# A change to a kernel

A Trainium2 kernel in raw Bass. Each change is traced through the code before it is run; then its result is given, and at the end why.

## The inputs

The reference program's inputs, by name, type and shape:

~~~text
x: float32 [1250, 1024]
src: int32 [21250]
dst: int32 [21250]
edge_weight: float32 [21250]
L0_gnn_bias: float32 [1024]
L1_gnn_rms_w: float32 [1024]
L1_gnn_W_down: float32 [1024, 256]
L1_gnn_Wl: float32 [256, 256]
L1_gnn_Wr: float32 [256, 256]
L1_gnn_att: float32 [4, 64]
L1_gnn_W_up: float32 [256, 1024]
L2_gnn_W: float32 [1024, 1024]
L2_gnn_b: float32 [1024]
L3_gnn_W_self0: float32 [1024, 1024]
L3_gnn_W_neigh0: float32 [1024, 1024]
L3_gnn_b0: float32 [1024]
L3_gnn_W_self1: float32 [1024, 1024]
L3_gnn_W_neigh1: float32 [1024, 1024]
L3_gnn_b1: float32 [1024]
~~~

## The kernel

This version passes the check below. Parts that the changes do not touch are left out, as marked.

~~~python
from contextlib import ExitStack
import concourse.bass as bass
from concourse import mybir
DT = mybir.dt
F32, F32R, I32 = DT.float32, DT.float32r, DT.int32
ALU = mybir.AluOpType
ACT = mybir.ActivationFunctionType
AX = mybir.AxisListType
P = 128
NODES, EDGES = 1250, 21250
FEAT, HID, HEADS = 1024, 256, 4
HEAD_DIM = HID // HEADS
BLOCKS = -(-NODES // P)
ROWS = BLOCKS * P
KB = FEAT // P
HALF = 512
PART = P // 2
QUAD = HALF // P
PAIR = 2 * P
SUB = 55
SUBS = -(-NODES // SUB)
SUB_TILES = 8
WINDOW = SUB_TILES * P
GROUP = 32
ROW_GROUPS = 6
FINE = 8
ROW_FINES = GROUP // FINE * ROW_GROUPS
ROW_EDGES = GROUP * ROW_GROUPS
ROUNDS = -(-P * ROW_EDGES // WINDOW)
EDGES_HELD = (ROUNDS + 1) * WINDOW + P * ROW_EDGES
CELL = 11
CELL_VIEW = 2 * P
CELL_COLS = CELL * BLOCKS
BATCH = 4
BATCHES = -(-NODES // (CELL * BATCH))
CELLS = BATCH * BATCHES
WEIGHT_BATCHES = -(-FEAT // (CELL * BATCH))
CELL_ROUNDS = -(-P * ROW_EDGES // CELL_VIEW)
FIELDS = 3
KH = HID // P
QUADS = SUB_TILES // QUAD
FAR_EDGE = 32768.0
NO_NODE = 4 * ROWS
EPS = 1e-5
RMS_EPS = 1e-6
SLOPE = 0.2
BOUND = 40.0
BIG_ROOT = 2.0 ** 50
class Memory:
    def __init__(self, nc, ctx, stage):
        self.nc, self.ctx, self.stage, self.named, self.gathered = nc, ctx, stage, [], []
    def sb(self, name, shape, dtype=F32, side=None):
        return self.ctx.enter_context(self.nc.sbuf_tensor(f"{self.stage}_{name}", shape, dtype, side=side))
    def ps(self, name, shape):
        return self.ctx.enter_context(self.nc.psum_tensor(f"{self.stage}_{name}", shape, F32))
    def sem(self, name):
        self.named.append(self.ctx.enter_context(self.nc.semaphore(f"{self.stage}_{name}")))
        return self.named[-1]
    def sems(self, name, n=2):
        return [self.sem(f"{name}{i}") for i in range(n)]
    def block(self, gpsimd_works=False):
        self.ctx.callback(self.clear)
        return self.ctx.enter_context(self.nc.Block(no_gpsimd_drain=not gpsimd_works))
    def clear(self):
        numbers = sorted(sem.num for sem in self.named)
        ends = [n for n in numbers if n + 1 not in numbers]
        if self.gathered:
            low = min(sem.num for sem in self.gathered)
            self.nc.gpsimd.dma_reset(range(low, low + len(self.gathered)))
        for first, last in zip([n for n in numbers if n - 1 not in numbers], ends):
            self.nc.gpsimd.sem_clear(range(first, last + 1))
        self.nc.all_engine_barrier(sem_only=True)
def setup(nc, io, g, edge_fields):
    with ExitStack() as ctx:
        m = Memory(nc, ctx, "setup")
        iota_i = m.sb("iota_i", [P, ROWS], I32)
        row_i = m.sb("row_i", [P, 1], I32)
        node_i = m.sb("node_i", [P, SUBS], I32)
        start_i = m.sb("start_i", [P, ROW_FINES], I32)
        row = m.sb("row", [P, 1])
        lower = m.sb("lower", [P, 1])
        held_row = m.sb("held_row", [P, 2])
        att = m.sb("att", [P, KH])
        dst_held = m.sb("dst_held", [P, ROW_FINES, FINE], I32)
        spans = m.sb("spans", [P, 2, ROW_GROUPS])
        starts = m.sb("starts", [P, 2, ROW_GROUPS])
        fine_spans = m.sb("fine_spans", [P, 2, ROW_FINES])
        fine_starts = m.sb("fine_starts", [P, 2, ROW_FINES])
        cell_nodes = m.sb("cell_nodes", [P, 2, CELLS])
        cell_hit = m.sb("cell_hit", [P, 2, CELLS, ROW_GROUPS])
        sub_nodes = m.sb("sub_nodes", [P, 2, SUBS])
        sub_hit = m.sb("sub_hit", [P, 2, SUBS, ROW_FINES])
        found = [m.sb(f"found{n}", [P, P]) for n in range(3)]
        most = [m.sb(f"most{n}", [P, 1]) for n in range(3)]
        cell_first = m.sb("cell_first", [P, 1])
        cell_span = m.sb("cell_span", [P, 1])
        edge_limits = m.sb("edge_limits", [1, 2 * SUBS])
        rounds = m.sb("rounds", [1, 2])
        found_t = [m.ps(f"found_t{n}", [P, P]) for n in range(3)]
        most_t = [m.ps(f"most_t{n}", [1, P]) for n in range(2)]
        ranges_loaded, att_loaded, made, ident_step = (
            m.sem(n) for n in "ranges_loaded att_loaded made ident_step".split())
        found_ready, found_turned, most_ready, most_turned = (
            m.sem(n) for n in "found_ready found_turned most_ready most_turned".split())
        one_ready, row_made, fields_landed = m.sem("one_ready"), m.sem("row_made"), m.sem("fields_landed")
        m.gathered = [fields_landed]
        block = m.block(gpsimd_works=True)
        @block.sync
        def _(sp):
            sp.dma_start(dst_held[:, :, :].rearrange("p g n -> p (g n)"), io["dst_by_row"])\
                .then_inc(ranges_loaded, 16)
            sp.dma_start(att[:, :], io["att_cols"]).then_inc(att_loaded, 16)
        @block.gpsimd
        def _(pool):
            pool.iota(iota_i[:, :], pattern=[[1, ROWS]], base=0, channel_multiplier=0).then_inc(made, 1)
            pool.iota(row_i[:, :], pattern=[[0, 1]], base=0, channel_multiplier=1).then_inc(made, 1)
            pool.iota(node_i[:, :], pattern=[[SUB, SUBS]], base=0, channel_multiplier=1).then_inc(made, 1)
            pool.iota(start_i[:, :], pattern=[[FINE, ROW_FINES]], base=0, channel_multiplier=ROW_EDGES)\
                .then_inc(made, 1)
            pool.memset(g["ident"][:, :], 0.0).then_inc(ident_step, 1)
            pool.wait_ge(ident_step, 1)
            pool.affine_select(out=g["ident"][:, :], in_=g["ident"][:, :], compare_op=ALU.not_equal,
                               fill=1.0, base=0, pattern=[[-1, P]], channel_multiplier=1).then_inc(made, 1)
            pool.wait_ge(row_made, 1)
            gather_fields(nc, g, edge_fields, fields_landed)
            pool.wait_ge(fields_landed, 16)
        @block.scalar
        def _(act):
            act.wait_ge(one_ready, 1)
            for part in range(2):
                nc.scalar.activation(g["counts_t"][:, part * BLOCKS // 2:(part + 1) * BLOCKS // 2, :],
                                     g["one"][:, :].unsqueeze(2).to_broadcast([P, BLOCKS // 2, ROWS]), ACT.Copy,
                                     scale=0.0)
            for part in range(2):
                clear_weights(nc, g, part)
        @block.vector
        def _(dve):
            nc.vector.memset(g["one"][:, :], 1.0).then_inc(one_ready, 1)
            nc.vector.memset(g["eps"][:, :], EPS)
            nc.vector.memset(g["rms_eps"][:, :], RMS_EPS)
            nc.vector.memset(g["att_rows"][:, :, :], 0.0)
            for n in range(3):
                nc.vector.memset(found[n][:, :], 0.0)
            dve.wait_ge(made, 5)
            nc.vector.tensor_copy(g["iota"][:, :], iota_i[:, :])
            nc.vector.tensor_copy(row[:, :], row_i[:, :])
            nc.vector.tensor_copy(fine_starts[:, 0, :], start_i[:, :])
            nc.vector.tensor_copy(starts[:, 0, :],
                                  start_i[:, :].rearrange("p (r f) -> p r f", f=GROUP // FINE)[:, :, 0])
            nc.vector.tensor_copy(cell_nodes[:, 0, :],
# ... lines 151 to 257 left out
def gather_fields(nc, g, edge_fields, landed):
    nc.gpsimd.indirect_dma_start(g["fields"][:, :, :].rearrange("g e f -> g (e f)"), None,
                                 edge_fields.rearrange("(r n) f -> r (n f)", n=GROUP),
                                 bass.IndirectOffsetOnAxis(g["cell_row"][0:CELLS, :], 0)).then_inc(landed, 16)
def clear_weights(nc, g, part):
    span = slice(part * WEIGHT_BATCHES // 2, (part + 1) * WEIGHT_BATCHES // 2)
    return nc.scalar.activation(g["weights_held"][0:CELL_COLS, span, :],
                                g["one"][0:CELL_COLS, :].unsqueeze(2)
                                .to_broadcast([CELL_COLS, WEIGHT_BATCHES // 2, BATCH * P]), ACT.Copy, scale=0.0)
def load_table(nc, g, function):
    nc.scalar.activation(g["table_loaded"][:, :], g["one"][:, :], function)
def build_graph(nc, g, edge_fields, wt_d, w_hi, w_lo, xt_first, xt_d):
    COUNT_LAG, FILL = 1, 8
# ... lines 271 to 312 left out
            def load_weights(k):
                sp.dma_start(w_lo[:, k, :].bitcast(F32), wt_d[k * P:(k + 1) * P, 0:FEAT]).then_inc(raw_ready[k], 16)
# ... lines 315 to 366 left out
            def add_counts(b):
                nodes = slice(b * BATCH * CELL, (b + 1) * BATCH * CELL)
                held = g["counts_t"][:, :, nodes]
                dve.wait_ge(counted, b + 1)
                nc.vector.tensor_tensor(held, count_ps[b % 2][:, :].rearrange("p (n a) -> p a n", a=BLOCKS),
                                        held.bitcast(F32), ALU.add).then_inc(added, 1)
            def add_weights(b):
                held = g["weights_held"][0:CELL_COLS, b, :]
                dve.wait_ge(cells_done, b + 1)
                nc.vector.tensor_tensor(held, weight_ps[b % 2][:, :], held, ALU.add).then_inc(weight_out, 1)
# ... lines 377 to 410 left out
            def split_weights(k):
                act.wait_ge(raw_ready[k], 16)
                nc.scalar.activation(w_hi[:, k, :], w_lo[:, k, :].bitcast(F32), ACT.Copy)
# ... lines 414 to 417 left out
                    if high_at[k] == b:
                        split_weights(k)
            act.wait_ge(rooted, 1)
            nc.scalar.activation(g["root"][:, :], g["degree"][:, :], ACT.Sqrt, bias=g["one"][:, :])\
                .then_inc(rooted, 1)
        @block.tensor
        def _(pe):
            for n, (held, made) in enumerate(((key, key_made), (part, part_made))):
                pe.wait_ge(made, 1)
                for t in range(2):
                    nc.tensor.transpose(turn_ps[0][:, (2 * n + t) * CELLS:(2 * n + t + 1) * CELLS],
                                        held[:, t * P:(t + 1) * P], g["ident"][0:CELLS, 0:CELLS])\
                        .then_inc(fields_turned, 1)
            for t in range(2):
                nc.tensor.transpose(turn_ps[1][:, t * CELLS:(t + 1) * CELLS], weight[:, t * P:(t + 1) * P],
                                    g["ident"][0:CELLS, 0:CELLS]).then_inc(weight_turned, 1)
            def add_cells(b):
                s = b % 2
                pe.wait_ge(src_ready, b + 1)
                pe.wait_ge(key_ready, b + 1)
                if b >= 2:
                    pe.wait_ge(added, b - 1)
                for c in range(BATCH):
                    for t in range(2):
                        last = nc.tensor.matmul(count_ps[s][:, c * CELL_COLS:(c + 1) * CELL_COLS],
                                                src_hot[s][:, 2 * c + t, :], key_hot[s][:, 2 * c + t, :],
                                                start=(t == 0), stop=(t == 1))
                last.then_inc(counted, 1)
                if b < WEIGHT_BATCHES:
                    pe.wait_ge(weighted_ready, b + 1)
                    if b >= 2:
                        pe.wait_ge(weight_out, b - 1)
                    for c in range(BATCH):
                        for t in range(2):
                            last = nc.tensor.matmul(weight_ps[s][:, c * P:(c + 1) * P],
                                                    key_hot[s][:, 2 * c + t, :].bitcast(F32),
                                                    src_weight[s][:, 2 * c + t, :], start=(t == 0), stop=(t == 1))
                    last.then_inc(cells_done, 1)
                else:
                    pe.wait_ge(counted, b + 1)
                    pe.sem_inc(cells_done, 1)
            def add_degrees(j):
                pe.wait_ge(added, whole_at[j])
                for a in range(BLOCKS):
                    last = nc.tensor.matmul(degree_ps[:, j, :], g["counts_t"][:, a, j * P:(j + 1) * P], ones[:, :],
                                            start=(a == 0), stop=(a == BLOCKS - 1))
                last.then_inc(degrees_summed, 1)
            def fill(n):
                for _ in range(n):
                    nc.tensor.matmul(turn_ps[1][:, 0:PAIR], picked(g, 0, 2), picked(g, 0, 4), start=True, stop=True)
            pe.wait_ge(weight_kept, 1)
            for b in range(BATCHES + 1):
                if b < BATCHES:
                    add_cells(b)
                if WEIGHT_BATCHES <= b < BATCHES:
                    fill(FILL)
                for j in range(BLOCKS):
                    if whole_at[j] + COUNT_LAG + 1 == b:
                        add_degrees(j)
            for j in range(BLOCKS):
                if whole_at[j] + COUNT_LAG + 1 > BATCHES:
                    add_degrees(j)
            fill(2 * FILL)
def picked(g, first, end):
    return g["pick"][:, first:end, :].rearrange("p x n -> p (x n)")
def rows(dram, tile):
    return dram[bass.ds(tile * P, P), :]
class WeightSplit:
    def __init__(self, m, name, dram, width, blocks=KB, scale=None):
        self.dram, self.width, self.blocks, self.scale = dram, width, blocks, scale
        self.slots = blocks
        self.hi = m.sb(f"{name}_hi", [P, blocks, width], F32R)
        self.lo = m.sb(f"{name}_lo", [P, blocks, width], F32R)
        self.raw = m.sb(f"{name}_raw", [P, self.slots, width])
        self.raw_ready = m.sems(f"{name}_raw_ready", self.slots)
        self.raw_free = m.sem(f"{name}_raw_free")
        self.hi_ready = m.sem(f"{name}_hi_ready")
    def load(self, sp):
        for k in range(self.blocks):
            if k >= self.slots:
                sp.wait_ge(self.raw_free, k - self.slots + 1)
            sp.dma_start(self.raw[:, k % self.slots, :], self.dram[k * P:(k + 1) * P, :])\
                .then_inc(self.raw_ready[k % self.slots], 16)
    def high(self, act, nc, blocks=None):
        for k in blocks or range(self.blocks):
            act.wait_ge(self.raw_ready[k % self.slots], 16 * (k // self.slots + 1))
            scale = 1.0 if self.scale is None else self.scale[:, k:k + 1]
            nc.scalar.activation(self.hi[:, k, :], self.raw[:, k % self.slots, :], ACT.Copy, scale=scale)\
                .then_inc(self.hi_ready, 1)
    def low(self, dve, nc):
        for k in range(self.blocks):
            dve.wait_ge(self.hi_ready, k + 1)
            scale = 1.0 if self.scale is None else self.scale[:, k:k + 1]
            nc.vector.scalar_tensor_tensor(out=self.lo[:, k, :], in0=self.raw[:, k % self.slots, :], scalar=scale,
                                           in1=self.hi[:, k, :].bitcast(F32), op0=ALU.mult,
                                           op1=ALU.subtract).then_inc(self.raw_free, 1)
    def wait(self, pe, k):
        pe.wait_ge(self.raw_free, k + 1)
def product(nc, out, hi, lo, split, width=FEAT):
    step = min(width, HALF)
    for k in range(split.blocks):
        split.wait(nc.tensor, k)
        for t, (x, w) in enumerate(((hi, split.hi), (hi, split.lo), (lo, split.hi))):
            for a in range(0, width, step):
                last = nc.tensor.matmul(out[:, a:a + step], x[:, k, :], w[:, k, a:a + step],
                                        start=(k == 0 and t == 0),
                                        stop=(k == split.blocks - 1 and t == 2))
    return last
class Norm:
    def __init__(self, m):
        self.stats = m.sb("ln_stats", [P, 2, 6])
        self.mean_var = m.sb("ln_mean_var", [P, 2])
        self.rstd = m.sb("ln_rstd", [P, 1])
        self.var_ready, self.std_ready = m.sem("ln_var_ready"), m.sem("ln_std_ready")
    def root(self, act, nc, g, n):
        act.wait_ge(self.var_ready, n)
        nc.scalar.activation(self.rstd[:, :], self.mean_var[:, 1:2], ACT.Sqrt, bias=g["eps"][:, :])\
            .then_inc(self.std_ready, 1)
    def program(self, dve, nc, out, x, n):
        for h in range(2):
            nc.vector.bn_stats(self.stats[:, h, :], x[:, h * HALF:(h + 1) * HALF])
        dve.drain()
        nc.vector.bn_aggr(self.mean_var[:, :], self.stats[:, :, :]).then_inc(self.var_ready, 1)
        dve.wait_ge(self.std_ready, n)
        nc.vector.reciprocal(self.rstd[:, :], self.rstd[:, :])
        dve.drain()
        return nc.vector.tensor_scalar(out, x, self.mean_var[:, 0:1], self.rstd[:, :], ALU.subtract,
                                       ALU.mult)
def front_stage(nc, g, io, w_hi, w_lo, xt_first, x1_d, xl_d, xr_d, loop_d, best, summed, first_src, dst_wide):
    EARLY, CLEAR, LAST_FILL = BLOCKS - 3, 4, 48
    LAST_ROW, OWN_ROWS = (BLOCKS - 1) * P, 56
    with ExitStack() as ctx:
        m = Memory(nc, ctx, "front")
        rms_w = m.sb("rms_w", [P, KB])
        w = WeightSplit(m, "down", io["L1_gnn_W_down"], HID, scale=rms_w)
        left = WeightSplit(m, "left", io["L1_gnn_Wl"], HID, blocks=KH)
        right = WeightSplit(m, "right", io["L1_gnn_Wr"], HID, blocks=KH)
        bias = m.sb("bias", [P, FEAT])
        x = m.sb("x", [P, 2, FEAT])
        y = m.sb("y", [P, 2, FEAT])
        xt_hi = [m.sb(f"xt_hi{u}", [P, KB, P], F32R) for u in range(2)]
        xt_lo = [m.sb(f"xt_lo{u}", [P, KB, P], F32R) for u in range(2)]
        xt = [xt_first, m.sb("xt1", [P, KB, P])]
        yt_hi = m.sb("yt_hi", [P, KB, P], F32R)
        yt_lo = m.sb("yt_lo", [P, KB, P], F32R)
        square = m.sb("square", [P, FEAT])
        rms = m.sb("rms", [P, 2, 2])
        down = m.sb("down", [P, HID])
        xl = m.sb("xl", [P, 2, HID])
        xr = [m.sb(f"xr_{part}", [P, 2, HID], F32R) for part in ("hi", "lo")]
        att_row = m.sb("att_row", [P, HID])
        loop_sum = m.sb("loop_sum", [P, HID])
        loop_score = m.sb("loop_score", [P, 2, HEADS])
        dt_hi = m.sb("dt_hi", [P, KH, P], F32R)
        dt_lo = m.sb("dt_lo", [P, KH, P], F32R)
        norm = Norm(m)
        y_ps = m.ps("y_ps", [P, FEAT])
        yt_ps = m.ps("yt_ps", [P, KB * P])
        down_ps = m.ps("down_ps", [P, HID])
        dt_ps = m.ps("dt_ps", [P, HID])
        xl_ps = m.ps("xl_ps", [P, HID])
        xr_ps = m.ps("xr_ps", [P, HID])
        names = "rms_ready bias_ready w_lo_ready xt_hi_ready xt_lo_ready multiplied y_ps_free bias_added normed turned " \
                "squared yt_hi_ready yt_lo_ready down_whole down_ready down_turned dt_hi_ready dt_lo_ready " \
                "xl_whole xl_ready xr_hi_ready xr_lo_ready xr_ready xr_whole att_ready best_clear first_loaded last_scored"
        s = {n: m.sem(n) for n in names.split()}
        x_ready, xt_ready, y_stored = m.sems("x_ready"), m.sems("xt_ready"), m.sems("y_stored")
        xl_stored, xr_stored = m.sems("xl_stored"), m.sems("xr_stored")
        block = m.block()
        def own_messages(engine, first, end, heads):
            for h in heads:
                own_xl = bass.AP(xl_d.tensor, first * SUB * HID + h * HEAD_DIM,
                                 [[HID, OWN_ROWS], [SUB * HID, end - first], [1, HEAD_DIM]])
                engine.dma_start(summed[0:OWN_ROWS, first:end, h, 0:HEAD_DIM], own_xl).then_inc(g["own_loaded"], 16)
        def own_scores(engine, first, end, nodes=PART):
            for t in range(2):
                scores = bass.AP(loop_d.tensor, first * SUB * HEADS + t * KH,
                                 [[HEADS, nodes], [SUB * HEADS, end - first], [1, KH]])
                engine.dma_start(best[t * PART:t * PART + nodes, first:end, :], scores)\
                    .then_inc(g["own_loaded"], 16)
        def last_scores(engine, t):
            for j in range(LAST_ROW // SUB, SUBS):
                first = max(j * SUB, LAST_ROW)
                end = min(j * SUB + PART, first + 16 * ((ROWS - first) // 16))
                engine.dma_start(best[t * PART + first - j * SUB:t * PART + end - j * SUB, j, :],
                                 loop_score[first - LAST_ROW:end - LAST_ROW, (BLOCKS - 1) % 2, t * KH:(t + 1) * KH])\
                    .then_inc(s["last_scored"], 16)
        def messages_stored(engine, tiles):
            for u in range(2):
                engine.wait_ge(xl_stored[u], 16 * ((tiles + 1 - u) // 2))
        def scores_stored(engine, tiles):
            for u in range(2):
                engine.wait_ge(xr_stored[u], 48 * ((tiles + 1 - u) // 2))
        @block.sync
        def _(sp):
            def load_turned(tile):
                u = tile % 2
                if tile >= 2:
                    sp.wait_ge(s["xt_lo_ready"], tile - 1)
                sp.dma_start(xt[u][:, :, :].rearrange("p b n -> p (b n)"), rows(io["x_t"], tile))\
                    .then_inc(xt_ready[u], 16)
            def load_plain(tile):
                u = tile % 2
                if tile >= 2:
                    sp.wait_ge(s["y_ps_free"], tile - 1)
                sp.dma_start(x[:, u, :], rows(io["x"], tile)).then_inc(x_ready[u], 16)
            def store_normed(tile):
                u = tile % 2
                sp.wait_ge(s["normed"], tile + 1)
                sp.dma_start(rows(x1_d, tile), y[:, u, :]).then_inc(y_stored[u], 16)
            def store_heads(tile):
                u = tile % 2
                sp.wait_ge(s["xl_ready"], tile + 1)
                sp.dma_start(rows(xl_d, tile), xl[:, u, :]).then_inc(xl_stored[u], 16)
                sp.wait_ge(s["xr_lo_ready"], tile + 1)
                for d, part in zip(xr_d, xr):
                    sp.dma_start(rows(d, tile), part[:, u, :].bitcast(F32)).then_inc(xr_stored[u], 16)
                sp.wait_ge(s["xr_whole"], tile + 1)
                if tile < BLOCKS - 1:
                    sp.dma_start(rows(loop_d, tile), loop_score[:, u, :]).then_inc(xr_stored[u], 16)
                else:
                    last_scores(sp, 0)
            load_turned(1)
            load_plain(0)
            sp.dma_start(bias[:, :], io["L0_gnn_bias"].partition_broadcast(P)).then_inc(s["bias_ready"], 16)
            sp.dma_start(rms_w[:, :], io["rms_cols"]).then_inc(s["rms_ready"], 16)
            w.load(sp)
            load_plain(1)
            left.load(sp)
            right.load(sp)
            sp.dma_start(att_row[:, :], io["L1_gnn_att"].partition_broadcast(P)).then_inc(s["att_ready"], 16)
            first_edge = sp.value_load(g["edge_first"][0:1, 0:1], min_val=0, max_val=P * ROW_EDGES - FINE)
            window = bass.ds(first_edge, WINDOW)
            sp.dma_start(first_src[:, :], io["src_held"][window].rearrange("(p t) -> p t", p=P))\
                .then_inc(s["first_loaded"], 16)
            sp.dma_start(dst_wide[:, :], io["dst_held"][window].partition_broadcast(P)).then_inc(s["first_loaded"], 16)
            for tile in range(BLOCKS):
                if tile + 2 < BLOCKS:
                    load_turned(tile + 2)
                    load_plain(tile + 2)
                if tile == EARLY + 2:
                    sp.wait_ge(s["best_clear"], 1)
                    messages_stored(sp, EARLY)
                    scores_stored(sp, EARLY)
                    own_messages(sp, 0, EARLY * P // SUB, range(HEADS))
                    own_scores(sp, 0, EARLY * P // SUB)
                store_normed(tile)
                if tile >= 2:
                    store_heads(tile - 2)
            for tile in range(BLOCKS - 2, BLOCKS):
                store_heads(tile)
            messages_stored(sp, BLOCKS)
            own_messages(sp, EARLY * P // SUB, SUBS, range(HEADS // 2))
            scores_stored(sp, BLOCKS - 1)
            sp.wait_ge(xr_stored[(BLOCKS - 1) % 2], 48 * (BLOCKS // 2) - 16)
            sp.wait_ge(s["last_scored"], 2 * 16 * (SUBS - LAST_ROW // SUB))
            sp.wait_ge(s["first_loaded"], 32)
            for u in range(2):
                sp.wait_ge(y_stored[u], 16 * (BLOCKS // 2))
        @block.tensor
        def _(pe):
# ... lines 679 to 704 left out
            def multiply_turned(tile):
                pe.wait_ge(s["yt_lo_ready"], tile + 1)
                pe.wait_ge(s["down_ready"], tile)
                product(nc, down_ps, yt_hi, yt_lo, w, width=HID).then_inc(s["down_whole"], 1)
            def turn_down(tile):
                pe.wait_ge(s["down_ready"], tile + 1)
                pe.wait_ge(s["dt_lo_ready"], tile)
                for k in range(KH):
                    last = nc.tensor.transpose(dt_ps[:, k * P:(k + 1) * P], down[:, k * P:(k + 1) * P],
                                               g["ident"][:, :])
                last.then_inc(s["down_turned"], 1)
            def multiply_down(tile):
                pe.wait_ge(s["dt_lo_ready"], tile + 1)
                pe.wait_ge(s["xr_ready"], tile)
                product(nc, xl_ps, dt_hi, dt_lo, left, width=HID)
                product(nc, xr_ps, dt_hi, dt_lo, right, width=HID).then_inc(s["xl_whole"], 1)
# ... lines 721 to 737 left out
        def _(act):
# ... lines 739 to 755 left out
            def take_turned(tile):
                act.wait_ge(s["turned"], tile + 1)
                if tile >= 1:
                    act.wait_ge(s["down_whole"], tile)
                nc.scalar.activation(yt_hi[:, :, :].rearrange("p b n -> p (b n)"), yt_ps[:, :], ACT.Copy)\
                    .then_inc(s["yt_hi_ready"], 1)
            def take_down(tile):
                act.wait_ge(s["down_turned"], tile + 1)
                if tile >= 1:
                    act.wait_ge(s["xl_whole"], tile)
                nc.scalar.activation(dt_hi[:, :, :].rearrange("p b n -> p (b n)"), dt_ps[:, :], ACT.Copy)\
                    .then_inc(s["dt_hi_ready"], 1)
# ... lines 768 to 772 left out
                nc.scalar.activation(xr[0][:, u, :], xr_ps[:, :], ACT.Copy).then_inc(s["xr_hi_ready"], 1)
                if tile >= 2:
                    act.wait_ge(xl_stored[u], 16 * (tile // 2))
                nc.scalar.activation(xl[:, u, :], xl_ps[:, :], ACT.Copy).then_inc(s["xl_ready"], 1)
            split_x(0)
            load_table(nc, g, ACT.Sqrt)
            split_x(1)
            for tile in range(BLOCKS + 2):
                if tile >= 2:
                    take_heads(tile - 2)
                if tile < BLOCKS:
                    norm.root(act, nc, g, tile + 1)
                    square_sum(tile)
                if tile == 0:
                    act.wait_ge(s["rms_ready"], 16)
                    for split in (w, left, right):
                        split.high(act, nc)
                if tile == 0:
                    take_turned(0)
                if tile + 2 < BLOCKS:
                    split_x(tile + 2)
                if 1 <= tile <= BLOCKS:
                    take_down(tile - 1)
                if 1 <= tile < BLOCKS:
                    take_turned(tile)
            scores_stored(act, BLOCKS - 1)
            own_scores(act, EARLY * P // SUB, LAST_ROW // SUB)
            own_scores(act, LAST_ROW // SUB, LAST_ROW // SUB + 1, LAST_ROW % SUB)
            act.wait_ge(s["xr_whole"], BLOCKS)
            last_scores(act, 1)
            messages_stored(act, BLOCKS)
            own_messages(act, EARLY * P // SUB, SUBS, range(HEADS // 2, HEADS))
        @block.vector
        def _(dve):
            def split_x(tile):
                u = tile % 2
                dve.wait_ge(s["xt_hi_ready"], tile + 1)
                if tile >= 2:
                    dve.wait_ge(s["multiplied"], tile - 1)
                nc.vector.tensor_tensor(xt_lo[u][:, :, :], xt[u][:, :, :],
                                        xt_hi[u][:, :, :].bitcast(F32), ALU.subtract).then_inc(s["xt_lo_ready"], 1)
            def add_bias(tile):
                u = tile % 2
                dve.wait_ge(x_ready[u], 16 * (tile // 2 + 1))
                nc.vector.tensor_tensor(x[:, u, :], x[:, u, :], bias[:, :], ALU.add).then_inc(s["bias_added"], 1)
            def finish(tile):
                u = tile % 2
                dve.wait_ge(s["bias_added"], tile + 1)
                if tile >= 2:
                    dve.wait_ge(y_stored[u], 16 * (tile // 2))
                    dve.wait_ge(s["squared"], tile - 1)
                    dve.wait_ge(s["turned"], tile - 1)
                dve.wait_ge(s["multiplied"], tile + 1)
                nc.vector.tensor_tensor(y[:, u, :], y_ps[:, :], x[:, u, :], ALU.add).then_inc(s["y_ps_free"], 1)
                dve.drain()
                norm.program(dve, nc, y[:, u, :], y[:, u, :], tile + 1).then_inc(s["normed"], 1)
            def scale_down(tile):
                u = tile % 2
                dve.wait_ge(s["squared"], tile + 1)
                nc.vector.reciprocal(rms[:, u, 1:2], rms[:, u, 1:2])
                dve.drain()
                dve.wait_ge(s["down_whole"], tile + 1)
                if tile >= 1:
                    dve.wait_ge(s["down_turned"], tile)
                nc.vector.tensor_scalar(down[:, :], down_ps[:, :], rms[:, u, 1:2], None, ALU.mult)\
                    .then_inc(s["down_ready"], 1)
            def take_turned(tile):
                dve.wait_ge(s["yt_hi_ready"], tile + 1)
                nc.vector.tensor_tensor(yt_lo[:, :, :].rearrange("p b n -> p (b n)"), yt_ps[:, :],
                                        yt_hi[:, :, :].rearrange("p b n -> p (b n)").bitcast(F32),
                                        ALU.subtract).then_inc(s["yt_lo_ready"], 1)
            def take_down(tile):
                dve.wait_ge(s["dt_hi_ready"], tile + 1)
                nc.vector.tensor_tensor(dt_lo[:, :, :].rearrange("p b n -> p (b n)"), dt_ps[:, :],
                                        dt_hi[:, :, :].rearrange("p b n -> p (b n)").bitcast(F32),
                                        ALU.subtract).then_inc(s["dt_lo_ready"], 1)
            def take_heads(tile):
                u = tile % 2
                dve.wait_ge(s["xr_hi_ready"], tile + 1)
                nc.vector.tensor_tensor(xr[1][:, u, :], xr_ps[:, :], xr[0][:, u, :].bitcast(F32), ALU.subtract)\
                    .then_inc(s["xr_lo_ready"], 1)
                dve.wait_ge(s["xl_ready"], tile + 1)
                nc.vector.tensor_tensor(loop_sum[:, :], xr_ps[:, :], xl[:, u, :], ALU.add)\
                    .then_inc(s["xr_ready"], 1)
                dve.drain()
                nc.vector.scalar_tensor_tensor(out=loop_sum[:, :], in0=loop_sum[:, :], scalar=SLOPE,
                                               in1=loop_sum[:, :], op0=ALU.mult, op1=ALU.max)
                dve.drain()
                nc.vector.tensor_tensor(loop_sum[:, :], loop_sum[:, :], att_row[:, :], ALU.mult)
                dve.drain()
                nc.vector.tensor_reduce(loop_score[:, u, :].rearrange("p (t k) -> p k t", t=2),
                                        loop_sum[:, :].rearrange("p (k t d) -> p k t d", k=KH, t=2),
                                        AX.X, ALU.add).then_inc(s["xr_whole"], 1)
            split_x(0)
            for k in range(KB):
                nc.vector.tensor_tensor(w_lo[:, k, :], w_lo[:, k, :].bitcast(F32), w_hi[:, k, :].bitcast(F32),
                                        ALU.subtract).then_inc(s["w_lo_ready"], 1)
            split_x(1)
            dve.wait_ge(s["bias_ready"], 16)
            add_bias(0)
            for tile in range(BLOCKS + 2):
                if tile < BLOCKS:
                    finish(tile)
                if tile == BLOCKS - 1:
                    scale_down(tile - 1)
                if tile >= 2:
                    take_heads(tile - 2)
                if 1 <= tile <= BLOCKS and tile != BLOCKS - 1:
                    scale_down(tile - 1)
                if tile == 0:
                    for split in (w, left, right):
                        split.low(dve, nc)
                    dve.wait_ge(s["att_ready"], 16)
                    add_bias(1)
                    take_turned(0)
                if tile + 2 < BLOCKS:
                    split_x(tile + 2)
                    add_bias(tile + 2)
                if 1 <= tile <= BLOCKS:
                    take_down(tile - 1)
                if 1 <= tile < BLOCKS:
                    take_turned(tile)
                if tile == CLEAR:
                    nc.vector.memset(best[:, :, :], 0.0)
                    nc.vector.memset(summed[:, :, :, :], 1.0).then_inc(s["best_clear"], 1)
def attention_stage(nc, g, src_d, dst_d, xl_d, xr_d, best, summed, x1_d, mixed_d, fetched, first_src, dst_wide):
    UNITS = QUADS * KH
    LAST = SUBS * UNITS
    FIRST_FILL, LAST_FILL = 32, 24
    RAWS = len(fetched.raw)
    FETCH_VISITS, SPLIT_VISITS = (4, 4, 5, 5, 6, 9, 12, 15, 18, 21), (5, 9, 12, 15, 18)
    AHEAD_VISIT, AHEAD_NEEDS = 17, -(-len(fetched.mixed) * P // SUB)
    rounds = nc.values_load(g["rounds"][0:1, 1:2], min_val=1, max_val=ROUNDS)
    with nc.Fori(0, rounds) as again, ExitStack() as ctx:
        m = Memory(nc, ctx, "attention")
        def slots(name, shape, dtype=F32, n=2):
            return [m.sb(f"{name}{s}", shape, dtype) for s in range(n)]
        src = [first_src] + slots("src", [P, SUB_TILES], I32)
        dst = slots("dst", [P, SUB_TILES], I32, 3)
        xr = slots("xr", [P, HID], F32R, 3)
        got = slots("got", [P, SUB_TILES, HID], F32, 3)
        hot_t = slots("hot_t", [P, WINDOW], F32R, 3)
        scaled = slots("scaled", [P, HALF])
        bent = slots("bent", [P, HALF], F32, 3)
        far = slots("far", [P, WINDOW], F32, 3)
        score_rows = m.sb("score_rows", [P, HALF], F32R)
        apart = slots("apart", [P, HALF], F32, UNITS)
        unit_max = slots("unit_max", [P, QUADS, KH])
        new_best = slots("new_best", [P, KH], F32R)
        fall = slots("fall", [P, KH])
        shift = slots("shift", [P, P + 2 * HEADS], F32R)
        shifted_rows = m.sb("shifted_rows", [P, HALF])
        clamped = m.sb("clamped", [P, QUAD, QUADS * HEADS])
        keep = slots("keep", [SUB, HEADS])
        hot = slots("hot", [P, SUB_TILES + 1, SUB])
        weighted = slots("weighted", [P, SUB_TILES, HEADS, HEAD_DIM + 1])
        inverse = m.sb("inverse", [SUB, HEADS])
        mixed = slots("mixed", [SUB, HID])
        nothing = m.sb("nothing", [ROWS - SUB * SUBS, HEAD_DIM])
        message_ps = [m.ps(f"message_ps{s}", [P, HALF]) for s in range(2)]
        spread_ps = [m.ps(f"spread_ps{s}", [P, HALF]) for s in range(2)]
        row_ps = [m.ps(f"row_ps{s}", [P, HALF]) for s in range(2)]
        mix_ps = [m.ps(f"mix_ps{s}", [P, HALF]) for s in range(2)]
        cleared, nothing_made, nothing_stored = (m.sem(n) for n in "cleared nothing_made nothing_stored".split())
        src_ready, dst_ready, xr_ready, raw_ready = (
            m.sems(f"{n}_ready", k) for n, k in (("src", 3), ("dst", 3), ("xr", 3), ("raw", RAWS)))
        dst_wide_ready, w_high_ready, w_low_ready, next_loaded, ahead_loaded = (
            m.sem(n) for n in "dst_wide_ready w_high_ready w_low_ready next_loaded ahead_loaded".split())
        got_ready = [m.sems(f"got_ready{s}_", QUADS) for s in range(3)]
        m.gathered = [sem for slot in got_ready for sem in slot]
        hot_t_ready, message_ready, scaled_ready, bent_ready, scored, rows_ready, far_ready, spread_out, maxed = (
            m.sem(n) for n in
            "hot_t_ready message_ready scaled_ready bent_ready scored rows_ready far_ready spread_out maxed".split())
        fall_ready, shift_ready, shifted, shifted_out, turned, clamp_ready, exp_ready, keep_ready, hot_ready = (
            m.sem(n) for n in
            "fall_ready shift_ready shifted shifted_out turned clamp_ready exp_ready keep_ready hot_ready".split())
        weighed, mixed_in, out_ready = (m.sem(n) for n in "weighed mixed_in out_ready".split())
        mixed_stored = m.sems("mixed_stored")
        block = m.block(gpsimd_works=True)
        @block.sync
        def _(sp):
            def load(j):
                base = sp.value_load(g["edge_first"][0:1, j:j + 1], min_val=0, max_val=P * ROW_EDGES - FINE)
                edge = sp.snap(base + again * WINDOW, min_val=0, max_val=EDGES_HELD - WINDOW)
                window = bass.ds(edge, WINDOW)
                if j >= 3:
                    sp.wait_ge(got_ready[j % 3][QUADS - 1], 16 * QUAD * (j // 3))
                if j >= 1:
                    sp.dma_start(src[j % 3][:, :], src_d[window].rearrange("(p t) -> p t", p=P))\
                        .then_inc(src_ready[j % 3], 16)
                    sp.wait_ge(far_ready, j)
                    sp.dma_start(dst_wide[:, :], dst_d[window].partition_broadcast(P)).then_inc(dst_wide_ready, 16)
                if j >= 3:
                    sp.wait_ge(shifted, j - 2)
                else:
                    sp.wait_ge(cleared, j + 1)
                held = min(PART, 32 * ((ROWS - j * SUB) // 32))
                for part in range(2):
                    sp.dma_start(xr[j % 3][part * PART:part * PART + held, :].bitcast(F32),
                                 xr_d[part][j * SUB:j * SUB + held, :]).then_inc(xr_ready[j % 3], 16)
                if j >= 3:
                    sp.wait_ge(hot_ready, j - 2)
                sp.dma_start(dst[j % 3][:, :], dst_d[window].rearrange("(p t) -> p t", p=P))\
                    .then_inc(dst_ready[j % 3], 16)
            def fetch(k):
                if k >= RAWS:
                    sp.wait_ge(w_low_ready, k - RAWS + 1)
                sp.dma_start(fetched.raw[k % RAWS][:, :], fetched.rows[k]).then_inc(raw_ready[k % RAWS], 16)
            def load_next():
                base = sp.value_load(g["edge_first"][0:1, 0:1], min_val=0, max_val=P * ROW_EDGES - FINE)
                edge = sp.snap(base + again * WINDOW + WINDOW, min_val=0, max_val=EDGES_HELD - WINDOW)
                window = bass.ds(edge, WINDOW)
                last = SUBS - 1 - (SUBS - 1) % 3
                sp.wait_ge(got_ready[0][QUADS - 1], 16 * QUAD * (last // 3 + 1))
                sp.dma_start(src[0][:, :], src_d[window].rearrange("(p t) -> p t", p=P)).then_inc(next_loaded, 16)
                sp.wait_ge(far_ready, SUBS)
                sp.dma_start(dst_wide[:, :], dst_d[window].partition_broadcast(P)).then_inc(next_loaded, 16)
            def load_ahead():
                for t, tile in enumerate(fetched.x):
                    sp.dma_start(tile[:, :], rows(x1_d, t)).then_inc(ahead_loaded, 16)
                for b in range(2):
                    sp.wait_ge(mixed_stored[b], 16 * ((AHEAD_NEEDS + 1 - b) // 2))
                for t, tile in enumerate(fetched.mixed):
                    sp.dma_start(tile[:, :], rows(mixed_d, t)).then_inc(ahead_loaded, 16)
            def store(j):
                sp.wait_ge(out_ready, j + 1)
                sp.dma_start(mixed_d[j * SUB:(j + 1) * SUB, :], mixed[j % 2][:, :])\
                    .then_inc(mixed_stored[j % 2], 16)
            load(0)
            load(1)
            load(2)
            sp.wait_ge(nothing_made, 1)
            for h in range(HEADS):
                sp.dma_start(mixed_d[SUB * SUBS:ROWS, h * HEAD_DIM:(h + 1) * HEAD_DIM], nothing[:, :])\
                    .then_inc(nothing_stored, 16)
            load(3)
            for j in range(4, SUBS):
                load(j)
                store(j - 4)
                for k, visit in enumerate(FETCH_VISITS):
                    if j == visit:
                        fetch(k)
                if j == AHEAD_VISIT:
                    load_ahead()
            load_next()
            for j in range(SUBS - 4, SUBS):
                store(j)
            sp.wait_ge(next_loaded, 32)
            sp.wait_ge(nothing_stored, 16 * HEADS)
            sp.wait_ge(ahead_loaded, 16 * (len(fetched.x) + len(fetched.mixed)))
            for r in range(RAWS):
                sp.wait_ge(raw_ready[r], 16 * (len(fetched.rows) // RAWS))
            for s in range(2):
                sp.wait_ge(mixed_stored[s], 16 * ((SUBS + 1 - s) // 2))
        @block.gpsimd
        def _(pool):
            for j in range(SUBS):
                s = j % 3
                if j >= 1:
                    pool.wait_ge(src_ready[s], 16 * (j // 3 + (1 if s else 0)))
                for t in range(SUB_TILES):
# ... lines 1034 to 1077 left out
            def take_shift(j):
                pe.wait_ge(shift_ready, j + 1)
                for a in range(QUADS):
                    last = nc.tensor.matmul(row_ps[j % 2][:, :], shift[j % 2][:, (1 - a) * HEADS:(1 - a) * HEADS + P],
                                            hot_t[j % 3][:, a * HALF:(a + 1) * HALF], start=False,
                                            stop=(a == QUADS - 1), skip_group_check=True)
                last.then_inc(shifted, 1)
            def turn(j):
                pe.wait_ge(shifted_out, j + 1)
                for t in range(QUAD):
                    last = nc.tensor.matmul(row_ps[j % 2][:, t * P:(t + 1) * P], shifted_rows[:, t * P:(t + 1) * P],
                                            g["ident"][:, :], is_transpose=True, start=(t == 0),
                                            stop=(t == QUAD - 1), skip_group_check=True)
                last.then_inc(turned, 1)
# ... lines 1092 to 1103 left out
            def fill(n):
                for _ in range(n):
                    nc.tensor.matmul(mix_ps[1][:, 0:PAIR], picked(g, 0, 2), picked(g, 0, 4), start=True, stop=True)
# ... lines 1107 to 1136 left out
        def _(act):
# ... lines 1138 to 1152 left out
            def scale(i):
                act.wait_ge(message_ready, i + 1)
                if i >= 2:
                    act.wait_ge(bent_ready, i - 1)
                nc.scalar.activation(scaled[i % 2][:, :], message_ps[i % 2][:, :], ACT.Copy, scale=SLOPE)\
                    .then_inc(scaled_ready, 1)
            def take_rows(j):
                act.wait_ge(scored, (j + 1) * UNITS)
                if j >= 1:
                    act.wait_ge(spread_out, j * UNITS)
                nc.scalar.activation(score_rows[:, :], row_ps[j % 2][:, :], ACT.Copy).then_inc(rows_ready, 1)
# ... lines 1164 to 1172 left out
            def take_shifted(j):
                act.wait_ge(shifted, j + 1)
                if j >= 1:
                    act.wait_ge(turned, j)
                nc.scalar.activation(shifted_rows[:, :], row_ps[j % 2][:, :], ACT.Copy).then_inc(shifted_out, 1)
# ... lines 1178 to 1184 left out
            def high(k):
                act.wait_ge(raw_ready[k % RAWS], 16 * (k // RAWS + 1))
                nc.scalar.activation(fetched.hi[k], fetched.raw[k % RAWS][:, :], ACT.Copy).then_inc(w_high_ready, 1)
            find_nodes(0)
            for i in range(LAST + 2 * UNITS):
# ... lines 1190 to 1198 left out
                if q == 3 and 1 <= j <= SUBS:
                    take_shifted(j - 1)
                    keep_sums(j - 1)
                if q == 3 and j in SPLIT_VISITS:
                    high(SPLIT_VISITS.index(j))
        @block.vector
        def _(dve):
            def clear(s):
                nc.vector.memset(xr[s][:, :].bitcast(F32), 0.0).then_inc(cleared, 1)
            def bend(i):
                dve.wait_ge(scaled_ready, i + 1)
                if i >= 3:
                    dve.wait_ge(scored, i - 2)
                nc.vector.tensor_tensor(bent[i % 3][:, :], message_ps[i % 2][:, :], scaled[i % 2][:, :], ALU.max)\
                    .then_inc(bent_ready, 1)
# ... lines 1214 to 1236 left out
            def keep_best(j):
                dve.wait_ge(fall_ready, j + 1)
                nc.vector.tensor_copy(best[:, j, :], new_best[j % 2][:, :].bitcast(F32))
# ... lines 1240 to 1247 left out
            def clamp(j):
                dve.wait_ge(turned, j + 1)
                if j >= 1:
                    dve.wait_ge(exp_ready, j)
                nc.vector.tensor_scalar(clamped[:, :, :], row_ps[j % 2][:, :].rearrange("p (t r) -> p t r", r=P)
                                        [:, :, 0:QUADS * HEADS], BOUND, None, ALU.min).then_inc(clamp_ready, 1)
# ... lines 1254 to 1282 left out
            def low(k):
                dve.wait_ge(w_high_ready, k + 1)
                nc.vector.tensor_tensor(fetched.lo[k], fetched.raw[k % RAWS][:, :], fetched.hi[k].bitcast(F32),
                                        ALU.subtract).then_inc(w_low_ready, 1)
# ... lines 1287 to 1294 left out
            for i in range(LAST + 3 * UNITS):
# ... lines 1296 to 1313 left out
                if q == 3 and 3 <= j <= SUBS + 2:
                    finish(j - 3)
                if q == 0 and j - 1 in SPLIT_VISITS:
                    low(SPLIT_VISITS.index(j - 1))
class Fetched:
    def __init__(self, m, io):
# ... lines 1320 to 1329 left out
GCN, GCN_SUM, SELF, NEIGH, HIDDEN_SUM, SELF_NEXT, NEIGH_NEXT, LAST_SUM = range(8)
def layers_stage(nc, g, io, mixed_d, x1_d, x2_d, x3_d, self_d, hidden_d, out_d, fetched):
    DENSE, SUMS, TURNED = (GCN, SELF, NEIGH, SELF_NEXT, NEIGH_NEXT), (GCN_SUM, HIDDEN_SUM, LAST_SUM), (SELF, SELF_NEXT)
    PHASES, LAST = 8, BLOCKS - 1
    MIXED_SLOTS, UP_SLOTS, UP_AHEAD, MIXED_AHEAD = len(fetched.mixed), 3, 2, 3
    SPLIT, RAWS = len(fetched.w_hi), len(fetched.raw)
    WEIGHTS = {SELF: io["L3_gnn_W_self0"], NEIGH: io["L3_gnn_W_neigh0"], SELF_NEXT: io["L3_gnn_W_self1"],
               NEIGH_NEXT: io["L3_gnn_W_neigh1"]}
    STORED = {GCN: x2_d, GCN_SUM: x3_d, SELF: self_d, HIDDEN_SUM: hidden_d, SELF_NEXT: self_d, LAST_SUM: out_d}
    NORMED = (GCN, GCN_SUM, LAST_SUM)
    BIASES = {GCN_SUM: io["L2_gnn_b"], SELF: io["L3_gnn_b0"], SELF_NEXT: io["L3_gnn_b1"]}
    EVEN, ODD = range(0, BLOCKS, 2), range(1, BLOCKS, 2)
    SIDE_LOADS = ([(GCN_SUM, 0), (SELF, 0)] + [(HIDDEN_SUM, t) for t in EVEN] + [(SELF_NEXT, 0)]
                  + [(LAST_SUM, t) for t in EVEN])
    REST_LOADS = ([(GCN_SUM, t) for t in range(BLOCKS)] + [(HIDDEN_SUM, t) for t in ODD]
                  + [(SELF_NEXT, t) for t in range(BLOCKS)] + [(LAST_SUM, t) for t in ODD])
    def unit(phase, t):
        return phase * BLOCKS + t
    def output(phase, t):
        return list(STORED).index(phase) * BLOCKS + t
    def turn_number(phase, t):
        return (0 if phase == GCN else 1 + TURNED.index(phase)) * BLOCKS + t
    def sum_number(phase, t):
        return SUMS.index(phase) * BLOCKS + t
    def raw_number(phase, k):
        return KB - SPLIT + list(WEIGHTS).index(phase) * KB + k if phase in WEIGHTS else k - SPLIT
# ... lines 1356 to 1387 left out
        def up_tile(t):
            return (x[0], x[1], rest)[t % UP_SLOTS][:, :]
        def mixed_turn(t):
            return turn_ps[:, t % 2 * HALF:t % 2 * HALF + KH * P]
        def stored(engine, phase, t):
            o = output(phase, t)
            engine.wait_ge(y_stored[o % 2], 16 * (o // 2 + 1))
# ... lines 1395 to 1397 left out
            def load_mixed(t):
                sp.wait_ge(mixed_turned, t - MIXED_SLOTS + 1)
                sp.dma_start(mixed[t % MIXED_SLOTS][:, :], rows(mixed_d, t)).then_inc(mixed_ready[t % MIXED_SLOTS], 16)
            def load_up(t):
                if t >= UP_SLOTS:
                    sp.wait_ge(up_free, t - UP_SLOTS + 1)
                sp.dma_start(up_tile(t), rows(x1_d, t)).then_inc(up_ready[t % UP_SLOTS], 16)
# ... lines 1405 to 1420 left out
            def load_bias(phase):
                before = SIDE_LOADS.index((phase, 0))
                if before:
                    sp.wait_ge(side_free, before)
                sp.dma_start(side[:, :], BIASES[phase].partition_broadcast(P)).then_inc(side_ready, 16)
# ... lines 1426 to 1477 left out
            def load_raw(r, rows_in):
                pool.wait_ge(w_low_ready, r - RAWS + 1)
                pool.dma_start(raw[r % RAWS], rows_in).then_inc(raw_ready[r % RAWS], 16)
            def load_weight(phase, k):
                load_raw(raw_number(phase, k), rows(WEIGHTS[phase], k))
            def store(phase, t):
                o = output(phase, t)
                pool.wait_ge(y_ready, o + 1)
                pool.dma_start(rows(STORED[phase], t), y[o % 2][:, :]).then_inc(y_stored[o % 2], 16)
# ... lines 1487 to 1601 left out
            def fill(n):
                for _ in range(n):
                    nc.tensor.matmul(y_ps[1][:, 0:HALF], fetched.up_hi[0][:, 0:P], fetched.up_lo[0][:, 0:HALF],
                                     start=True, stop=True)
# ... lines 1606 to 1651 left out
            def take_mixed(t):
                act.wait_ge(mixed_turned, t + 1)
                if t >= 2:
                    act.wait_ge(up_multiplied, t - 1)
                nc.scalar.activation(mixed_hi[t % 2][:, :, :].rearrange("p b n -> p (b n)"), mixed_turn(t), ACT.Copy)\
                    .then_inc(mixed_high, 1)
# ... lines 1658 to 1666 left out
            def take_dense(phase, t):
                n = unit(phase, t)
                act.wait_ge(multiplied, n + 1)
                scale = g["root"][:, t:t + 1] if phase == GCN else 1.0
                nc.scalar.activation(hi[t], y_ps[n % 2][:, :], ACT.Copy, scale=scale).then_inc(dense_high, 1)
# ... lines 1672 to 1704 left out
            def weight_low(phase, k):
                r = raw_number(phase, k)
                dve.wait_ge(w_high_ready, r + 1)
                nc.vector.tensor_tensor(w_lo[k], raw[r % RAWS], w_hi[k].bitcast(F32), ALU.subtract)\
                    .then_inc(w_low_ready, 1)
            def take_mixed(t):
                dve.wait_ge(mixed_high, t + 1)
                nc.vector.tensor_tensor(mixed_lo[t % 2][:, :, :].rearrange("p b n -> p (b n)"), mixed_turn(t),
                                        mixed_hi[t % 2][:, :, :].rearrange("p b n -> p (b n)").bitcast(F32),
                                        ALU.subtract).then_inc(mixed_low, 1)
            def take_turned(phase, t):
                dve.wait_ge(turned_high, turn_number(phase, t) + 1)
                nc.vector.tensor_tensor(lo[t], turn_ps[:, :], hi[t].bitcast(F32), ALU.subtract).then_inc(turned_low, 1)
            def take_dense(phase, t):
                n = unit(phase, t)
                dve.wait_ge(dense_high, (DENSE.index(phase) // 2) * BLOCKS + t + 1)
                scale = g["root"][:, t:t + 1] if phase == GCN else 1.0
                nc.vector.scalar_tensor_tensor(out=lo[t], in0=y_ps[n % 2][:, :], scalar=scale, in1=hi[t].bitcast(F32),
                                               op0=ALU.mult, op1=ALU.subtract).then_inc(y_ps_free, 1)
            def add_loops(t):
                dve.wait_ge(counts_ready[t % 2], 16 * (t // 2 + 1))
                nc.vector.tensor_tensor(counts[t % 2][:, t, :], counts[t % 2][:, t, :].bitcast(F32), g["ident"][:, :],
                                        ALU.add).then_inc(loop_added, 1)
# ... lines 1728 to 1734 left out
            def normalise(phase, t, out):
                norm.program(dve, nc, out, out, NORMED.index(phase) * BLOCKS + t + 1).then_inc(y_ready, 1)
# ... lines 1737 to 1856 left out
def graph_layers(nc, io, out):
    def dram(name, shape):
        return nc.dram_tensor(name, shape, F32, kind="Internal").ap()
# ... lines 1860 to 1919 left out
def kernel(**inputs):
# ... lines 1921 to 1924 left out
    def pad(a, size, value):
        return np.concatenate([a, np.full(size - a.shape[0], value, a.dtype)])
    def columns(a):
        return np.ascontiguousarray(a.reshape(-1, P).T)
# ... lines 1929 to 1948 left out
    io = {n: nc.dram_tensor(f"in_{n}", a.shape, mybir.dt.from_np(a.dtype), kind="ExternalInput").ap()
          for n, a in arrays.items()}
    out = nc.dram_tensor("out", (ROWS, FEAT), F32, kind="ExternalOutput").ap()
# ... lines 1952 to 1955 left out
~~~

## The check

Each version is built for the chip and then run in the instruction-level simulator with its race detector on. The run must end, and the outputs must be finite and agree with the reference within bounds. A version can fail by a data race, a semaphore race, a deadlock, NaN or inf, wrong values, a read of memory that it has not written, or a refusal by the build. The simulator fills memory that was never written with NaN and refuses most reads of bytes that still belong to an earlier tile. The race detector takes semaphore waits and drains, with what follows from them, as order. Queue order serves between TensorE's matmuls and transposes, except in the row-tile case below; on another engine it does not order a compute instruction's write after an earlier compute instruction's read, whatever the distance. It also counts as data races, when nothing orders them, two engines on one PSUM bank and 32-partition quadrant, reads included; two matmuls from different row tiles of one tiling mode into one bank and quadrant; and two Pool instructions in which different Q7 cores both read or both write the same 16 partitions, the cores being counted from each operand's start partition. A wait on an engine's compute instruction covers its earlier compute instructions. Most reads of SBUF or PSUM bytes last written under another tensor's name are refused, padding included.

## Change 1, to the kernel above

~~~diff
--- before.py
+++ after.py
@@ -17,7 +17,7 @@
 PART = P // 2
 QUAD = HALF // P
 PAIR = 2 * P
-SUB = 55
+SUB = 60
 SUBS = -(-NODES // SUB)
 SUB_TILES = 8
 WINDOW = SUB_TILES * P
@@ -545,7 +545,7 @@
                                        ALU.mult)
 def front_stage(nc, g, io, w_hi, w_lo, xt_first, x1_d, xl_d, xr_d, loop_d, best, summed, first_src, dst_wide):
     EARLY, CLEAR, LAST_FILL = BLOCKS - 3, 4, 48
-    LAST_ROW, OWN_ROWS = (BLOCKS - 1) * P, 56
+    LAST_ROW, OWN_ROWS = (BLOCKS - 1) * P, 60
     with ExitStack() as ctx:
         m = Memory(nc, ctx, "front")
         rms_w = m.sb("rms_w", [P, KB])
~~~

### Trace

1. Hunk 1: `SUB` goes from 55 to 60. It feeds `SUBS`, `nothing`, `keep`, `hot`, `inverse`, `mixed`, the node ranges in DRAM, and every loop over `SUBS`. Hunk 2: `OWN_ROWS` goes from 56 to 60, the partitions of `summed` that `own_messages` fills.

2. Derived numbers: `SUBS` = ceil(1250/60) = 21, formerly ceil(1250/55) = 23. `SUB * SUBS` = 1260 and `ROWS` = 1280, so `nothing` has 20 rows instead of 15. The tiles with a SUB axis hold at most 60 of the 64 partitions of `PART`.

3. Does `own_messages` leave `xl_d` or miss its source tiles? `EARLY * P // SUB` = 896//60 = 14. The first part covers subs 0 to 13, whose last row is 13*60+59 = 839, inside the 7 tiles waited for. The second covers subs 14 to 20, with rows up to 1259, below 1280, after `messages_stored(sp, BLOCKS)`. The access stays in bounds, and 60 partitions cover every node of a sub.

4. `own_scores` reads 64 nodes per sub. Sub 13 ends at 844, below 896. On ScalarE, subs 14 to 18 (`LAST_ROW // SUB` = 1152//60 = 19) end at 1080+64 = 1144, below 1152, so only tiles 0 to 8 are read. Sub 19 takes `LAST_ROW % SUB` = 12 nodes, rows 1140 to 1151. These rows are covered by `scores_stored(act, BLOCKS - 1)`.

5. `last_scores` runs j = 19 and 20. For j = 19, first = 1152 and end = min(1204, 1280) = 1204: partitions 12 to 63 take `loop_score[0:52]`, meeting the 12 nodes of step 4 exactly. For j = 20, first = 1200 and end = 1264: `loop_score[48:112]`. Two DMAs on each of two queues give 64, and the wait is `2 * 16 * (21 - 19)` = 64. That count agrees.

6. Attention loads: `held` for j = 20 is min(64, 32*(80//32)) = 64, rows 1200 to 1263, in bounds. `load_next` has last = 20 - 2 = 18 and waits for 16*4*7 on slot 0, which serves j = 0, 3, ..., 18, seven visits. The stores are 0 to 16 in the loop and 17 to 20 after it. The final `mixed_stored` waits are 11 and 10 stores, matching the even and odd j.

7. Does `load_ahead` at visit 17 wait on a store not yet issued? `store(13)` precedes it, so 14 stores are out. `AHEAD_NEEDS` is ceil(len*128/60), no greater than with 55, where 14 stores were also out at visit 17. That wait can be met.

8. The visits are constants: `FETCH_VISITS, SPLIT_VISITS = (4, 4, 5, 5, 6, 9, 12, 15, 18, 21), (5, 9, 12, 15, 18)`. The loop that uses them is `for j in range(4, SUBS):`, now j = 4 to 20, formerly up to 22. At j = 4 it issues `fetch(0)` and `fetch(1)`; at j = 12, `fetch(6)`; at j = 18, `fetch(8)`. No trip has j = 21, so `fetch(9)` is never issued.

9. Who waits for it? SP ends with `sp.wait_ge(raw_ready[r], 16 * (len(fetched.rows) // RAWS))` for each r. The `Fetched.__init__` lines that set both lengths are left out. Printed lines bound them: `fetched.rows[9]` was legal, so there are at least 10 rows. `fetch(9)` waits for `w_low_ready` of 10 - RAWS, and only five `low` calls exist, so RAWS is at least 5. Five fetches come up front and five follow the splits, which fits RAWS = 5 with 10 rows.

10. With RAWS = 5, slot 4 gets k = 4 (j = 6) and then should get k = 9. `raw_ready[4]` stops at 16, while the wait asks for 16*(10//5) = 32. Nothing else in the printed lines increments that semaphore; ScalarE's `high(4)` at visit 18 only waits for its first 16. SP never finishes its part of the block, and the closing barrier is not met. With RAWS = 10, `raw_ready[9]` would stay 0 against 16, also a hang. A value of 6 to 9 could let the wait pass on an earlier fetch and leave a weight block unfetched.

11. Could 60 nodes instead break on edge count? The mean is 60*17 = 1020 edges against a window of 1024, so a second round is likelier; the `Fori` over `rounds` exists for it. It is not reached if round one hangs.

12. Weighing: the front-stage arithmetic closes, and the unissued `fetch(9)` against SP's final count is the deciding fault, met on every schedule at the end of the first attention round. A deadlock is forecast.

Verdict before the run: it deadlocks (chance of passing: 4 in 100).

### Result

The version deadlocked.

~~~text
DeadlockException: Deadlock detected!
simulate(): machine quiescent with 5 timeline(s) still parked — deadlock:
  Core 0: SP waits for an instruction of its own.
  The program has branches, so an instruction said to be still to come may never run.
  Core 0: SP is stuck at I-4348 (EventSemaphore): attention_raw_ready4 (Sem213) is 16 and must be >= 32. SP I-3959 (DMACopy, kernel.py:980) adds 16 on each pass of its loop, and SP is stuck in that loop at I-4348.
  Core 0: DVE is stuck at I-8203 (EventSemaphore, just after kernel.py:1280): barrier_Pool_Activation_PE_DVE_SP_release (Sem97) is 0 and must be >= 1. PL I-8208 (EventSemaphore, just before kernel.py:71) would add 4, but comes 1 instruction after I-8207, where PL is stuck; 3 more instructions would add to it.
  Core 0: ACT is stuck at I-8199 (EventSemaphore, just after kernel.py:1182): barrier_Pool_Activation_PE_DVE_SP_release (Sem97) is 0 and must be >= 1. PL I-8208 (EventSemaphore, just before kernel.py:71) would add 4, but comes 1 instruction after I-8207, where PL is stuck; 3 more instructions would add to it.
  Core 0: PL is stuck at I-8207 (EventSemaphore, just before kernel.py:71): barrier_Pool_Activation_PE_DVE_SP_gather (Sem96) is 3 and must be >= 4. SP I-8204 (Drain) would add 1, but comes 2 instructions after I-4348, where SP is stuck; 15 more instructions would add to it.
  ... the rest is left out
~~~

## Trying a fix

Steps 8 to 10 found it: SP is stuck with `attention_raw_ready4` at 16 against 32, since visit 21 and its `fetch(9)` no longer occur at `SUBS` 21. The last fetch can go to a visit that exists and follows `low(4)`; visit 20 does, keeping `SUB` at 60.

~~~diff
--- before.py
+++ after.py
@@ -901,5 +901,5 @@
     FIRST_FILL, LAST_FILL = 32, 24
     RAWS = len(fetched.raw)
-    FETCH_VISITS, SPLIT_VISITS = (4, 4, 5, 5, 6, 9, 12, 15, 18, 21), (5, 9, 12, 15, 18)
+    FETCH_VISITS, SPLIT_VISITS = (4, 4, 5, 5, 6, 9, 12, 15, 18, 20), (5, 9, 12, 15, 18)
     AHEAD_VISIT, AHEAD_NEEDS = 17, -(-len(fetched.mixed) * P // SUB)
     rounds = nc.values_load(g["rounds"][0:1, 1:2], min_val=1, max_val=ROUNDS)
~~~

SP's loop reaches j = 20, so `fetch(9)` is issued and slot 4 reaches 32. Its wait for `w_low_ready` 5 is met by `low(4)` at VectorE's visit 19, whose inputs SP has already loaded. The other four engines had reached the closing barrier, so the first round has no further stall. The remaining risk is a second round, likelier at a mean of 1020 edges, or a wrong value from left-out lines tied to 55. A pass is likely. Chance of passing: 86 in 100.

The patched version passed the check.

The run confirms that `fetch(9)` is issued at visit 20 and that SP's closing wait is met; it was not run on a chip. The patch cures the fault: the missing load is issued, and `SUB` stays 60. It gives up one visit of room between the last split and the last fetch. The call could also stand between SP's loop and `load_next()`. The result does not show whether a second round ran.

## Why change 1 failed

The rule comes from the code: a wait must be matched by increments that the unrolled loop really issues. Before the change the loop ran to j = 22, so every entry of `FETCH_VISITS` fell on a trip and each slot got the fetches that SP's final wait counts.

A chip would hang too: its semaphore would also stay short of the count. The hang guide in the Trainium skill lists unsatisfiable semaphore waits as a cause of hangs.

The trace in hindsight. The forecast was right, and steps 8 to 10 decided it. The last sentence of step 2 is too wide: `hot` has `SUB` on a free axis and holds `P` partitions, so the limit of 60 partitions applies only to `keep`, `inverse` and `mixed`. The verdict does not rest on it. Step 9 inferred the lengths of `fetched.raw` and `fetched.rows` from printed uses, since `Fetched.__init__` is left out; the message's index 4 and count 32 support five slots with two fetches each. Step 11's doubt about more edges per sub, the front-stage arithmetic of steps 3 to 5, and the attention counts of steps 6 and 7 met no objection in the simulator: the patched version keeps `SUB = 60` and passes on the check's input.

To carry over. When a constant that sets a loop's trip count changes, check every hard-coded trip number compared with the loop index: one past the new end drops its work silently, and a later wait that counts that work then hangs.
